# A change to a kernel

A Trainium2 kernel in raw Bass. Each change is traced through the code before it is run; then its result is given, and at the end why.

## The inputs

From the reference program:

~~~python
kernel_name = 'mk_gnn_resnorm_d1_gnn_r32_950bf6'
~~~

The reference program's inputs, by name, type and shape:

~~~text
x: float32 [50000, 128]
src: int32 [50000]
dst: int32 [50000]
edge_attr_3: float32 [50000, 3]
edge_weight: float32 [50000]
L0_gnn_W_up0: float32 [32, 32]
L0_gnn_W_up1: float32 [32, 32]
L0_gnn_mlp_w0: float32 [8, 64]
L0_gnn_mlp_b0: float32 [64]
L0_gnn_mlp_w1: float32 [64, 64]
L0_gnn_mlp_b1: float32 [64]
L0_gnn_mlp_w2: float32 [64, 128]
L0_gnn_mlp_b2: float32 [128]
L0_gnn_W_out0: float32 [64, 32]
L0_gnn_W_out1: float32 [64, 32]
~~~

## The kernel

This version passes the check below. Parts that the changes do not touch are left out, as marked.

~~~python
from contextlib import ExitStack
import concourse.bass as bass
from concourse import mybir
from concourse.alu_op_type import AluOpType as ALU
F32 = mybir.dt.float32
I32 = mybir.dt.int32
ACT = mybir.ActivationFunctionType
AX_X = mybir.AxisListType.X
P = 128
N = 50000
E = 50000
D = 128
MUL = 32
NB = 8
HID = 64
AVG = 16.0
EPS = 1e-5
G = 4
ROWE = G * P
UNITS = -(-E // ROWE)
FULL = E // ROWE
TILES = UNITS * G
PAIRS = UNITS // 2
LAG = 4
STATS_AFTER = 4
NORM_AFTER = STATS_AFTER + 1
RATE = 2 / 3
PRE = 7
DENSE_FROM = 3
SPARE = 3 * P
MIDW = 9 * MUL
ROWS = 13
CHUNK = P * ROWS
CHUNKS = N // CHUNK
REST = N - CHUNKS * CHUNK
PIECE = 2500
PIECES = N // PIECE
ROUNDS = 3
SSTEPS = 5 + 3 * ROUNDS
RSQRT_BITS = float(0x5f3759df)
assert UNITS % 2 == 0 and LAG % 2 == 0 and UNITS <= P and FULL == UNITS - 1 and FULL >= 96
assert CHUNKS % 2 == 0 and N % PIECE == 0 and REST <= P
def bass_gnn(nc, x, src, dst, edge_vec, edge_len, W_up0, W_up1, w0, b0, w1, b1, w2, b2, W_out0, W_out1, out):
    acc = nc.dram_tensor("acc", (N + SPARE, D), F32, kind="Internal").ap()
    ctx = ExitStack()
    with ctx:
        def sb(name, shape, dt=F32):
            return ctx.enter_context(nc.sbuf_tensor(name, shape, dt))
        def psum(name, shape):
            return ctx.enter_context(nc.psum_tensor(name, shape, F32))
        def sem(name):
            return ctx.enter_context(nc.semaphore(name))
        ident = sb("ident", [P, P])
        backward = sb("backward", [P, P])
        earlier = sb("earlier", [P, P])
        dump_row = sb("dump_row", [P, 2], I32)
        dump_rowf = sb("dump_rowf", [P, 2])
        zeros = sb("zeros", [P, SPARE // P, D])
        centers = sb("centers", [P, NB])
        up_raw = sb("up_raw", [P, D])
        up = sb("up", [P, D])
        mlp0 = sb("mlp0", [G * NB, 2, 2 * HID])
        mlp1 = sb("mlp1", [2 * HID, 2 * HID])
        mlp2 = sb("mlp2", [2 * HID, 2, D])
        start = sb("start", [HID, 2])
        bias0 = sb("bias0", [2 * HID, 1])
        bias1 = sb("bias1", [2 * HID, 1])
        bias2 = sb("bias2", [P, D])
        out_raw = sb("out_raw", [P, 2, 2 * MUL])
        outw = sb("outw", [P, 2, 2 * MUL])
        src_raw = sb("src_raw", [UNITS, G, P], I32)
        dst_raw = sb("dst_raw", [UNITS, G, P], I32)
# ... lines 73 to 83 left out
        pieces = sb("pieces", [1, UNITS])
# ... lines 85 to 87 left out
        scatter_orders = sb("scatter_orders", [1, UNITS], I32)
# ... lines 89 to 97 left out
        gap_all = sb("gap_all", [P, UNITS, G])
        index = sb("index", [P, UNITS + LAG, 2, G], I32)
        vec_all = sb("vec_all", [P, TILES, 3])
        vec_sq = sb("vec_sq", [P, TILES, 3])
        norm = sb("norm", [P, TILES])
        len_all = sb("len_all", [P, TILES])
        len_clip = sb("len_clip", [P, TILES])
        basis_all = sb("basis_all", [P, TILES, NB])
        index_now = sb("index_now", [P, 2, 2, G], I32)
        sender = sb("sender", [P, 2, G, D])
        basis = sb("basis", [P, 2, G * NB])
        dst_now = sb("dst_now", [P, 2, G])
        basisT = sb("basisT", [G * NB, 2, P])
        senderT = sb("senderT", [P, 2, G * P])
        hid0 = sb("hid0", [2 * HID, 2, 2 * P])
        hid1 = sb("hid1", [2 * HID, 2, 2 * P])
        same = sb("same", [P, 2, G, P])
# ... lines 115 to 142 left out
        cleared = sem("cleared")
        consts = sem("consts")
        loaded = sem("loaded")
        edges_in = sem("edges_in")
        edges_f32 = sem("edges_f32")
        tile_ends = sem("tile_ends")
        planes = sem("planes")
        ends_ps = sem("ends_ps")
        act_planes = sem("act_planes")
        acc_init = sem("acc_init")
        spare_rows = sem("spare_rows")
        table_step = sem("table_step")
        tables = sem("tables")
        dve_pre = sem("dve_pre")
        act_pre = sem("act_pre")
        dump_ready = sem("dump_ready")
        prepared = sem("prepared")
        spans_ready = sem("spans_ready")
        weights = sem("weights")
        zeroed = sem("zeroed")
        index_in = sem("index_in")
        pool_staged = sem("pool_staged")
        pool_passed = sem("pool_passed")
        gathered = [sem(f"gathered{b}") for b in range(2)]
# ... lines 167 to 198 left out
        WEIGHT_DMAS = 1 + 3 + G + 2 + 2 + 4 + 1 + 4
        SPANS = [(0, 4 * G), (4 * G, TILES)]
        def load_edges(engine, arrays):
            for to, v, w in arrays:
                flat = v if w == 1 else v.rearrange("e c -> (e c)")
                rows = to[:, :, :].rearrange("r q p -> r (q p)") if w == 1 else to[:, :, :, :].rearrange("r q p c -> r (q p c)")
                engine.dma_start(rows[0:96, :], flat[0:96 * ROWE * w].rearrange("(r e) -> r e", r=96)
                                 ).then_inc(edges_in, 16)
            engine.wait_ge(cleared, 4)
            for to, v, w in arrays:
                flat = v if w == 1 else v.rearrange("e c -> (e c)")
                rows = to[:, :, :].rearrange("r q p -> r (q p)") if w == 1 else to[:, :, :, :].rearrange("r q p c -> r (q p c)")
                for r0, r1 in ((96, FULL), (FULL, UNITS)):
                    n = (min(E, r1 * ROWE) - r0 * ROWE) * w
                    engine.dma_start(rows[r0:r1, 0:n // (r1 - r0)],
                                     flat[r0 * ROWE * w:r0 * ROWE * w + n].rearrange("(r e) -> r e", r=r1 - r0)
                                     ).then_inc(edges_in, 16)
        def column(v):
            return v.rearrange("(k a) -> k a", a=1)
        def wide(a, axis, n):
            a = a.unsqueeze(axis)
            shape = list(a.shape)
            shape[axis] = n
            return a.broadcast_to(shape)
        def turns(a, w):
            return a.rearrange("p (j w) (q r) -> p w q j r", w=2, r=2)[:, w]
        def row_tiles(a, w):
            return a[:, 2 * w:2 * w + 2, 0:UNITS].rearrange("p q (j r) -> p q j r", r=2)
        @block.sync
        def _(sp):
            load_edges(sp, [(dst_raw, dst, 1), (vec_raw, edge_vec, 3)])
            sp.wait_ge(zeroed, 1)
            sp.dma_start(acc[N:N + SPARE, :].rearrange("(p k) d -> p k d", p=P), zeros[:, :, :]).then_inc(spare_rows, 16)
            for k in range(PIECES):
                if k >= 1:
                    sp.wait_ge(acc_init, 16 * k)
                rows = slice(N - (k + 1) * PIECE, N - k * PIECE)
                to, of = (a[rows, :].rearrange("n d -> (n d)").rearrange("(p f) -> p f", p=P) for a in (acc, x))
                sp.dma_start(to, of).then_inc(acc_init, 16)
            sp.wait_ge(acc_init, 16 * PIECES)
            sp.wait_ge(tables, 1)
            def load(h, b):
                c = 2 * h + b
                sp.wait_ge(stats_ready, c + 1)
                sp.wait_ge(normed_ready, c + 1)
                sp.dma_start(total[:, bass.ds(2 * (h % 2) + b, 1), :, :].rearrange("p b r d -> p (b r d)"),
                             acc[bass.ds(N - CHUNK - c * CHUNK, CHUNK), :].rearrange("(p r) d -> p (r d)", p=P)
                             ).then_inc(total_in[b], 16)
            def landed(j):
                for b in range(2):
                    for i in range(2, G):
                        sp.wait_ge(scattered[b][i], 16 * j + 16)
            def store(h, b):
                c = 2 * h + b
                sp.wait_ge(normed_ready, c + 5)
                sp.dma_start(out[bass.ds(N - CHUNK - c * CHUNK, CHUNK), :].rearrange("(p r) d -> p (r d)", p=P),
                             normed[:, b, :, :].rearrange("p r d -> p (r d)")).then_inc(stored[b], 16)
            def orders_of(at):
                order = sp.value_load(dense_orders[0:1, bass.ds(at, 1)], min_val=0, max_val=2 * CHUNKS - 2)
                return [(order // 4, b, (order // 2 if b else order) % 2) for b in range(2)]
            def pair(j, stores=True):
                if stores:
                    for h, b, now in orders_of(j + 1):
                        with sp.If(now):
                            store(h, b)
                for h, b, now in orders_of(j + NORM_AFTER):
                    with sp.If(now):
                        landed(j)
                        load(h, b)
            with sp.Fori(0, PAIRS - 1) as j:
                pair(j)
            pair(PAIRS - 1, stores=False)
            landed(PAIRS - 1)
            done = sp.value_load(done_count[0:1, 0:1], min_val=0, max_val=CHUNKS - 1)
            with sp.If(done % 2):
                load(done // 2, 1)
            with sp.If(CHUNKS - 1 - done):
                with sp.Fori((done + 1) // 2, CHUNKS // 2) as h:
                    for b in range(2):
                        load(h, b)
            sp.wait_ge(stats_ready, CHUNKS + 1)
            sp.wait_ge(normed_ready, CHUNKS + 1)
            sp.dma_start(total[0:REST, CHUNKS % 4, 0, :], acc[0:REST, :]).then_inc(total_in[0], 16)
            for b in range(2):
                sp.wait_ge(stored[b], 16 * (CHUNKS // 2 + 2 - b))
        @block.gpsimd
        def _(pool):
            pool.memset(src_raw[96:UNITS, :, :], 0).then_inc(cleared, 1)
            pool.iota(dst_raw[96:UNITS, :, :], [[0, G], [1, P]], base=N + 2 * P, channel_multiplier=0).then_inc(cleared, 1)
            pool.memset(len_raw[96:UNITS, :, :], 0.0).then_inc(cleared, 1)
            pool.memset(vec_raw[96:UNITS, :, :, :], 0.0).then_inc(cleared, 1)
            pool.wait_ge(cleared, 4)
            pool.iota(dump_row[:, :], [[P, 2]], base=N, channel_multiplier=1).then_inc(cleared, 1)
            for a in (up_raw[:, :], mlp0[:, :, :], mlp1[:, :], mlp2[:, :, :]):
                pool.memset(a, 0.0)
            pool.memset(out_raw[:, :, :], 0.0).then_inc(consts, 1)
            for k in range(NB):
                pool.memset(centers[:, k:k + 1], k / (NB - 1))
            pool.memset(ident[:, :], 0.0)
            pool.memset(backward[:, :], 0.0)
            pool.iota(by_index[:, :], [[1, PAIRS]], base=0, channel_multiplier=0,
                      allow_small_or_imprecise_dtypes=True)
            pool.memset(final[:, :], 0.0)
            pool.memset(dense_orders[:, :], 0)
            pool.memset(meet[:, :], 0.0)
            for a in least:
                pool.memset(a[:, :], float(N))
            pool.memset(earlier[:, :], 1.0).then_inc(consts, 1)
            pool.wait_ge(consts, 2)
            pool.affine_select(out=ident[:, :], in_=ident[:, :], compare_op=ALU.not_equal, fill=1.0,
                               base=0, pattern=[[-1, P]], channel_multiplier=1).then_inc(consts, 1)
            pool.affine_select(out=backward[:, :], in_=backward[:, :], compare_op=ALU.not_equal, fill=1.0,
                               base=1 - UNITS, pattern=[[1, P]], channel_multiplier=1).then_inc(consts, 1)
            pool.affine_select(out=earlier[:, :], in_=earlier[:, :], compare_op=ALU.is_gt, fill=0.0,
                               base=0, pattern=[[-1, P]], channel_multiplier=1).then_inc(consts, 1)
            def stage(s, b, gathers=True, scatters=True, reused=True):
                if reused:
                    pool.wait_ge(gathered[b], 8 * G * ((min(s, UNITS) if isinstance(s, int) else s) - b))
                if scatters:
                    pool.wait_ge(rows_ready, s - LAG + 1)
                first, last = (0 if gathers else 1), (2 if scatters else 1)
                pool.tensor_copy(index_now[:, b, first:last, :], index[:, bass.ds(s, 1), first:last, :]
                                 .rearrange("p s a i -> p (s a) i")).then_inc(pool_staged, 1)
            def step(s, b, gathers=True, scatters=True, reused=True, loop=True, following=None):
                v, c = s - LAG, (b + LAG) % 2
                if scatters:
                    order = pool.value_load(scatter_orders[0:1, bass.ds(v, 1)], min_val=0, max_val=4 * PIECES)
                    pool.wait_ge(acc_init, 16 * (order // 4) + 16)
                    meets = [order % 2] + (G - 1) * [(order // 2) % 2]
                pool.wait_ge(pool_staged, s + 1)
                if gathers and reused:
                    pool.wait_ge(senderT_ps, s - 1)
                if scatters:
                    pool.wait_ge(msg_ready, v + 1)
                pool.sem_inc(pool_passed, 1)
                for i in range(G):
                    if gathers:
                        pool.indirect_dma_start(sender[:, b, i, :], None, x,
                                                bass.IndirectOffsetOnAxis(ap=index_now[:, b, 0, i:i + 1], axis=0)
                                                ).then_inc(gathered[b], 16)
                    if scatters:
                        if i >= 1:
                            before = scattered[c][i - 1], 8 * (v - c) + 16
                        else:
                            before = scattered[1 - c][G - 1], 8 * (v - c) + 16 * c
                        if i >= 2:
                            pool.wait_ge(scattered[c][i - 2], 8 * (v - c) + 16)
                        elif loop:
                            pool.wait_ge(scattered[1 - c][G - 2 + i], 8 * (v - c) + 16 * c)
                        if loop:
                            pool.wait_ge(before[0], before[1] - 16 + 16 * meets[i])
                        elif i >= 1 or s > LAG:
                            pool.wait_ge(*before)
                        pool.sem_inc(pool_passed, 1)
                        pool.indirect_dma_start(acc, bass.IndirectOffsetOnAxis(ap=index_now[:, b, 1, i:i + 1], axis=0),
                                                msg[:, c, i, :], None, compute_op=ALU.add
                                                ).then_inc(scattered[c][i], 16)
                    if i == 1 and following is not None:
                        stage(s + 1, 1 - b, **following)
# ... lines 358 to 373 left out
        def _(pe):
            pe.wait_ge(consts, 5)
            pe.wait_ge(edges_f32, 1)
            pe.wait_ge(edges_in, 16 * 12)
# ... lines 378 to 381 left out
            for c, to in enumerate(ps_vec):
                for q in range(G):
                    mm = pe.transpose(to[:, q, 0:UNITS], vec_raw[:, q, :, c], backward[0:UNITS, 0:UNITS])
                mm.then_inc(planes, 1)
            pe.wait_ge(tile_ends, 2)
            for a, to in ((low_raw, ps_low), (high_raw, ps_high)):
                for q in range(G):
                    mm = pe.transpose(to[0:1, q, 0:UNITS], a[:, q:q + 1], backward[0:UNITS, 0:UNITS])
                mm.then_inc(ends_ps, 1)
            pe.wait_ge(weights, 5)
            pe.wait_ge(act_planes, 4)
            pe.wait_ge(prepared, 3)
            pe.wait_ge(index_in, 1)
            pe.wait_ge(loaded, 16 * WEIGHT_DMAS)
            def turn(u, k):
                b = k % 2
                pe.wait_ge(basis_staged, u + 1)
                if k >= 1:
                    pe.wait_ge(hid1_ready, u)
                pe.transpose(ps_hid[0:G * NB, 2, :], basis[:, b, :], ident[:, :]).then_inc(basisT_ps, 1)
                if k >= 1:
                    pe.wait_ge(same_ready, u)
# ... lines 404 to 418 left out
            def hidden1(u, k):
                pe.wait_ge(hid0_ready, u + 1)
                pe.matmul(ps_hid[:, 2:4, :], mlp1[:, :], hid0[:, k % 2, :], start=True, stop=True
                          ).then_inc(hid1_ps, 1)
# ... lines 423 to 448 left out
            def project_out(v, k):
# ... lines 450 to 458 left out
                mm.then_inc(msg_ps, 1)
            def unit(u, k, following=True, tail=False):
                if not tail:
                    hidden0(u, k)
                    project_up(u, k)
                if k >= 1:
                    sums(u - 1, k - 1, 0)
                if not tail:
                    hidden1(u, k)
                if k >= 1:
                    sums(u - 1, k - 1, 1)
                if not tail:
                    radial(u, k)
                if following and not tail:
                    turn(u + 1, k + 1)
                if k >= 1:
                    project_out(u - 1, k - 1)
# ... lines 476 to 478 left out
            with pe.Fori(1, PAIRS - 1) as j:
                for k in range(2):
                    unit(2 * j + k, 4 + k)
            unit(UNITS - 2, UNITS - 2)
            unit(UNITS - 1, UNITS - 1, following=False)
            unit(UNITS, UNITS, tail=True)
        @block.scalar
        def _(act):
            load_edges(act, [(src_raw, src, 1), (len_raw, edge_len, 1)])
            act.wait_ge(consts, 1)
            act.dma_start(up_raw[0:MUL, 0:MUL], W_up0).then_inc(loaded, 16)
            for c in range(3):
                rows = up_raw[MUL + c:MUL + c + 3 * (MUL - 1) + 1:3, MUL * (c + 1):MUL * (c + 2)]
                act.dma_start(rows, W_up1).then_inc(loaded, 16)
            for i in range(G):
                act.dma_start(mlp0[NB * i:NB * (i + 1), i // 2, HID * (i % 2):HID * (i % 2 + 1)], w0
                             ).then_inc(loaded, 16)
            for s in range(2):
                half = slice(HID * s, HID * (s + 1))
                act.dma_start(mlp1[half, half], w1).then_inc(loaded, 16)
                act.dma_start(mlp2[half, s, :], w2).then_inc(loaded, 16)
                act.dma_start(bias0[half, :], column(b0)).then_inc(loaded, 16)
                act.dma_start(bias1[half, :], column(b1)).then_inc(loaded, 16)
            act.dma_start(bias2[:, :], b2.partition_broadcast(P)).then_inc(loaded, 16)
            for b in range(2):
                act.dma_start(start[:, b:b + 1], column(b0)).then_inc(stored[b], 16)
            for h in range(2):
                for k in range(2):
                    w = W_out0 if h == 0 and k == 0 else W_out1
                    act.dma_start(out_raw[2 * MUL * k:2 * MUL * (k + 1), h, MUL * k:MUL * (k + 1)], w
                                 ).then_inc(loaded, 16)
            len_units = len_all[:, :].rearrange("p (v i) -> p v i", i=G)
            vec_units = vec_all[:, :, :].rearrange("p (v i) c -> p v i c", i=G)
            for k, (a, to) in enumerate([(ps_len, len_units)] + [(ps_vec[c], vec_units[:, :, :, c]) for c in range(3)]):
                act.wait_ge(planes, 3 + k)
                for w in range(2):
                    mm = act.copy(turns(to, w), row_tiles(a, w))
                mm.then_inc(act_planes, 1)
            def prepare(n):
                t0, t1 = SPANS[n]
                act.wait_ge(dve_pre, PRE * n + 2)
                act.activation(basis_all[:, t0:t1, :], basis_all[:, t0:t1, :], ACT.Square, scale=float(NB - 1)
                               ).then_inc(act_pre, 1)
                act.wait_ge(act_pre, 3 * n + 1)
                act.activation(basis_all[:, t0:t1, :], basis_all[:, t0:t1, :], ACT.Exp, scale=-0.5
                               ).then_inc(act_pre, 1)
                act.wait_ge(dve_pre, PRE * n + 5)
                act.activation(norm[:, t0:t1], norm[:, t0:t1], ACT.Sqrt).then_inc(act_pre, 1)
            prepare(0)
            act.wait_ge(loaded, 16 * WEIGHT_DMAS)
            act.mul(up[:, :], up_raw[:, :], MUL ** -0.5).then_inc(weights, 1)
            by = 1.0 / (AVG * (2 * MUL) ** 0.5)
            for k in range(4):
                for h in range(2):
                    rows = slice(MUL * k, MUL * (k + 1))
                    y = 3 ** 0.5 if k == 2 or (k == 0 and h == 1) else 1.0
                    mm = act.mul(outw[rows, h, :], out_raw[rows, h, :], by * y)
                mm.then_inc(weights, 1)
            def stage(u, k):
                b = k % 2
# ... lines 539 to 545 left out
            def msg_out(v, k):
                b = k % 2
                act.wait_ge(msg_ps, v + 1)
                if k >= 2:
                    for i in range(2, G):
                        act.wait_ge(scattered[b][i], 8 * (v - b))
                act.copy(msg[:, b, :, 0:MUL], ps_msg[:, :, 0:MUL])
                act.copy(msg[:, b, :, MUL:D].rearrange("p i (k c) -> p i c k", c=3),
                         ps_msg[:, :, MUL:D].rearrange("p i (c k) -> p i c k", c=3)).then_inc(msg_ready, 1)
            def turned(u, k, stage_next=True):
                b = k % 2
                act.wait_ge(basisT_ps, u + 1)
                act.copy(basisT[:, b, :], ps_hid[0:G * NB, 2, :]).then_inc(basisT_ready, 1)
                act.wait_ge(senderT_ps, u + 1)
                act.copy(senderT[:, b, :], ps_sT[:, :]).then_inc(senderT_ready, 1)
                if stage_next:
                    stage(u + 2, k)
            def unit(u, k, tail=False):
                b = k % 2
                if not tail:
                    act.wait_ge(hid0_ps, u + 1)
                    act.activation(hid0[:, b, :], ps_hid[:, 0:2, :].rearrange("p q e -> p (q e)"), ACT.Silu,
                                   bias=bias0[:, :]).then_inc(hid0_ready, 1)
                if k >= 1:
                    sums_out(u - 1, k - 1, 0)
                if not tail:
                    act.wait_ge(hid1_ps, u + 1)
                    act.activation(hid1[:, b, :], ps_hid[:, 2:4, :].rearrange("p q e -> p (q e)"), ACT.Silu,
                                   bias=bias1[:, :]).then_inc(hid1_ready, 1)
                if k >= 1:
                    sums_out(u - 1, k - 1, 1)
                if not tail and not (isinstance(u, int) and u + 1 >= UNITS):
                    turned(u + 1, k + 1, stage_next=not isinstance(u, int) or u + 3 < UNITS)
                if k >= 1:
                    msg_out(u - 1, k - 1)
            act.wait_ge(prepared, 4)
            act.wait_ge(spans_ready, 2)
            act.sem_inc(stats_ready, 2)
            act.sem_inc(normed_ready, 4)
            def normalise(h, b, part, rows=ROWS, parts=P, store=False):
                c = 2 * h + b
                if part == 0:
                    act.wait_ge(shift_ready, c + 1)
                    act.wait_ge(stored[b], 16 * h + 16)
                quarter = bass.ds(2 * (h % 2) + b, 1)
                half = (rows + 1) // 2
                for r in (range(half, rows) if part else range(half)):
                    mm = act.activation(normed[0:parts, b, r, :],
                                        total[0:parts, quarter, r, :].rearrange("p b d -> p (b d)"), ACT.Identity,
                                        scale=rstd[0:parts, b, r:r + 1], bias=shift[0:parts, b, r:r + 1])
                if part == 0 and rows > 1:
                    return
                mm.then_inc(normed_ready, 1)
                if not store:
                    return
                act.wait_ge(normed_ready, c + 5)
                if parts == P:
                    to = out[bass.ds(N - CHUNK - c * CHUNK, CHUNK), :].rearrange("(p r) d -> p (r d)", p=P)
                    act.dma_start(to, normed[:, b, :, :].rearrange("p r d -> p (r d)")).then_inc(stored[b], 16)
                else:
                    act.dma_start(out[0:parts, :], normed[0:parts, b, 0, :]).then_inc(stored[b], 16)
            def pair(j, k):
                order = act.value_load(dense_orders[0:1, bass.ds(j, 1)], min_val=0, max_val=2 * CHUNKS - 2)
                for part in range(2):
                    unit(2 * j + part, k + part)
                    for b in range(2):
                        with act.If((order // 2 if b else order) % 2):
                            normalise(order // 4, b, part)
            stage(0, 0)
            stage(1, 1)
            turned(0, 0)
            unit(0, 0)
            prepare(1)
            act.wait_ge(spans_ready, 4)
            unit(1, 1)
            act.wait_ge(tables, 1)
            with act.Fori(1, PAIRS - 2) as j:
                pair(j, 4)
            for j in range(PAIRS - 2, PAIRS):
                pair(j, 2 * j)
            unit(UNITS, UNITS, tail=True)
            done = act.value_load(done_count[0:1, 2:3], min_val=0, max_val=CHUNKS - 1)
            with act.If(done % 2):
                for part in range(2):
                    normalise(done // 2, 1, part, store=True)
# ... lines 631 to 637 left out
        def _(dve):
# ... lines 639 to 642 left out
            dve.wait_ge(edges_f32, 1)
            dve.tensor_reduce(low_raw[:, :], dst_rawf[:, :, :], AX_X, ALU.min).then_inc(tile_ends, 1)
            dve.tensor_reduce(high_raw[:, :], dst_rawf[:, :, :], AX_X, ALU.max).then_inc(tile_ends, 1)
            dve.wait_ge(planes, 1)
            for w in range(2):
# ... lines 648 to 663 left out
            dve.tensor_tensor(gap_all[:, :, :].rearrange("p v (h r) -> p (v h) r", r=2),
                              wide(dump_rowf[:, :], 1, TILES // 2),
                              dst_all[:, :, :].rearrange("p v (h r) -> p (v h) r", r=2), ALU.subtract
                              ).then_inc(prepared, 1)
            def prepare(n):
                t0, t1 = SPANS[n]
                tiles, first = slice(t0, t1), PRE * n
                dve.tensor_scalar(len_clip[:, tiles], len_all[:, tiles], 0.0, 1.0, ALU.max, ALU.min
                                  ).then_inc(dve_pre, 1)
                dve.wait_ge(dve_pre, first + 1)
                dve.tensor_tensor(basis_all[:, tiles, :], wide(len_clip[:, tiles], 2, NB),
                                  wide(centers[:, :], 1, t1 - t0), ALU.subtract).then_inc(dve_pre, 1)
                dve.tensor_scalar(len_all[:, tiles], len_all[:, tiles], 1.0, NB ** 0.5, ALU.is_le, ALU.mult
                                  ).then_inc(dve_pre, 1)
                dve.tensor_tensor(vec_sq[:, tiles, :], vec_all[:, tiles, :], vec_all[:, tiles, :], ALU.mult
                                  ).then_inc(dve_pre, 1)
                dve.wait_ge(dve_pre, first + 4)
                dve.tensor_reduce(norm[:, tiles], vec_sq[:, tiles, :], AX_X, ALU.add).then_inc(dve_pre, 1)
                dve.wait_ge(act_pre, 3 * n + 2)
                dve.tensor_tensor(basis_all[:, tiles, :], basis_all[:, tiles, :], wide(len_all[:, tiles], 2, NB),
                                  ALU.mult).then_inc(spans_ready, 1)
                dve.wait_ge(act_pre, 3 * n + 3)
                dve.tensor_scalar(norm[:, tiles], norm[:, tiles], 1e-12, None, ALU.add).then_inc(dve_pre, 1)
                dve.wait_ge(dve_pre, first + 6)
                dve.reciprocal(norm[:, tiles], norm[:, tiles]).then_inc(dve_pre, 1)
                dve.wait_ge(dve_pre, first + 7)
                dve.tensor_tensor(vec_all[:, tiles, :], vec_all[:, tiles, :], wide(norm[:, tiles], 2, 3), ALU.mult
                                  ).then_inc(spans_ready, 1)
            dve.wait_ge(act_planes, 4)
            prepare(0)
            dve.wait_ge(spans_ready, 2)
            dve.wait_ge(loaded, 16 * WEIGHT_DMAS)
            def equal_receivers(u, k):
                b = k % 2
                dst_col = dst_all[:, bass.ds(u, 1), :].rearrange("p v i -> p (v i)")
                dve.wait_ge(dst_ps, u + 1)
                if k >= 2:
                    dve.wait_ge(sum_ps[1], u - 1)
                dve.tensor_tensor(same[:, b, :, :], ps_dst[:, :, :], wide(dst_col, 2, P), ALU.is_equal
                                  ).then_inc(same_ready, 1)
                dve.wait_ge(same_ready, u + 1)
                for i in range(G):
                    mm = dve.tensor_tensor_reduce(junk[:, b, i, :], same[:, b, i, :], earlier[:, :], 1.0, 0.0,
                                                  ALU.mult, ALU.add, count[:, b, i:i + 1])
                mm.then_inc(counted, 1)
            def receiver_rows(u, k, step):
                b = k % 2
                if step == 0:
                    dve.wait_ge(counted, u + 1)
                    dve.scalar_tensor_tensor(out=rowf[:, b, :], in0=count[:, b, :], scalar=1.0,
                                             in1=gap_all[:, bass.ds(u, 1), :].rearrange("p v i -> p (v i)"),
                                             op0=ALU.min, op1=ALU.mult).then_inc(rowf_ready, 1)
                else:
                    dve.wait_ge(rowf_ready, u + 1)
                    dve.tensor_tensor(index[:, bass.ds(u + LAG, 1), 1, :].rearrange("p s i -> p (s i)"),
                                      rowf[:, b, :], dst_all[:, bass.ds(u, 1), :].rearrange("p v i -> p (v i)"),
                                      ALU.add).then_inc(rows_ready, 1)
            def products(u, k):
                b = k % 2
# ... lines 723 to 727 left out
                dve.wait_ge(wts_ps, u + 1)
                dve.tensor_tensor(w, ps_wts[:, :, :], wide(bias2[:, :], 1, G), ALU.add).then_inc(wts_ready, 1)
                dve.wait_ge(up_ps, u + 1)
                dve.tensor_tensor(pj, v, wide(y, 3, MUL), ALU.mult).then_inc(dve_step, 1)
                receiver_rows(u, k, 0)
                dve.wait_ge(wts_ready, u + 1)
# ... lines 734 to 744 left out
                dve.tensor_tensor(md[:, :, MUL:2 * MUL], w[:, :, 3 * MUL:D], dot[:, b, :, :], ALU.mult
                                  ).then_inc(mid_ready, 1)
            def unit(u, k, following=True):
                products(u, k)
                if following:
                    equal_receivers(u + 1, k + 1)
            def make_orders():
                steps = [0]
                def link(ins):
                    steps[0] += 1
                    ins.then_inc(table_step, 1)
                    dve.wait_ge(table_step, steps[0])
                lo, hi = (a[:, :, :].rearrange("p v i -> p (v i)") for a in (low, high))
                by_unit = meet[:, :].rearrange("p (v i) -> p v i", i=G)
                link(dve.tensor_tensor(meet[:, 1:TILES], hi[:, 0:TILES - 1], lo[:, 1:TILES], ALU.is_ge))
                link(dve.tensor_tensor(meet_too[:, 1:TILES], hi[:, 1:TILES], lo[:, 0:TILES - 1], ALU.is_ge))
                link(dve.tensor_tensor(meet[:, 1:TILES], meet[:, 1:TILES], meet_too[:, 1:TILES], ALU.mult))
                link(dve.tensor_reduce(meet_unit[:, :], by_unit[:, :, 1:G], AX_X, ALU.max))
                link(dve.tensor_reduce(pieces[:, :], high[:, :, :], AX_X, ALU.max))
                link(dve.tensor_scalar(piece_int[:, :], pieces[:, :], -(PIECE - 1) / 2, 1.0 / PIECE, ALU.add, ALU.mult))
                link(dve.tensor_copy(pieces[:, :], piece_int[:, :]))
                link(dve.tensor_scalar(pieces[:, :], pieces[:, :], float(PIECES - 1), 4.0, ALU.min, ALU.mult))
                link(dve.scalar_tensor_tensor(out=orders[:, :], in0=meet_unit[:, :], scalar=2.0, in1=pieces[:, :],
                                              op0=ALU.mult, op1=ALU.add))
                link(dve.tensor_tensor(scatter_orders[:, :], orders[:, :], by_unit[:, :, 0], ALU.add))
                link(dve.tensor_reduce(least[0][:, 0:UNITS], low[:, :, :], AX_X, ALU.min))
                link(dve.tensor_copy(least[1][:, 0:UNITS], least[0][:, 1:UNITS + 1]))
                now, reach = 1, 1
                link(dve.tensor_scalar(least[0][:, 0:UNITS], least[1][:, 0:UNITS], float(N), None, ALU.min))
                now = 0
                while reach < UNITS:
                    link(dve.tensor_tensor(least[1 - now][:, 0:UNITS], least[now][:, 0:UNITS],
                                           least[now][:, reach:UNITS + reach], ALU.min))
                    now, reach = 1 - now, 2 * reach
                by_pair = least[now][:, 0:UNITS].rearrange("p (j b) -> p j b", b=2)[:, :, 1]
                link(dve.tensor_scalar(final_int[:, :], by_pair, -(CHUNK - 1) / 2, 1.0 / CHUNK, ALU.add, ALU.mult))
                link(dve.tensor_copy(rising[:, :], final_int[:, :]))
                link(dve.tensor_scalar(rising[:, :], rising[:, :], float(CHUNKS - 1), None, ALU.min))
                link(dve.memset(rising[:, 0:DENSE_FROM], 0.0))
                link(dve.scalar_tensor_tensor(out=least[0][:, P:P + PAIRS], in0=by_index[:, :], scalar=-RATE,
                                              in1=rising[:, :], op0=ALU.mult, op1=ALU.add))
                now, reach = 0, 1
                while reach < PAIRS:
                    link(dve.tensor_tensor(least[1 - now][:, P:P + PAIRS], least[now][:, P:P + PAIRS],
                                           least[now][:, P - reach:P + PAIRS - reach], ALU.min))
                    now, reach = 1 - now, 2 * reach
                link(dve.scalar_tensor_tensor(out=least[now][:, P:P + PAIRS], in0=by_index[:, :], scalar=RATE,
                                              in1=least[now][:, P:P + PAIRS], op0=ALU.mult, op1=ALU.add))
                link(dve.tensor_scalar(final_int[:, :], least[now][:, P:P + PAIRS], -0.4, None, ALU.add))
                link(dve.tensor_copy(final[:, 1:1 + PAIRS], final_int[:, :]))
                for k, after in enumerate((0, STATS_AFTER, NORM_AFTER)):
                    dve.tensor_copy(done_count[:, k:k + 1], final[:, PAIRS - after:PAIRS - after + 1])
                link(dve.tensor_tensor(fresh[:, :], final[:, 1:1 + PAIRS], final[:, 0:PAIRS], ALU.subtract))
                link(dve.tensor_scalar(rising[:, :], final[:, 1:1 + PAIRS], -1.0, 0.0, ALU.add, ALU.max))
                link(dve.tensor_scalar(final_int[:, :], rising[:, :], -0.5, 0.5, ALU.add, ALU.mult))
                link(dve.tensor_copy(half_chunk[:, :], final_int[:, :]))
                link(dve.scalar_tensor_tensor(out=rising[:, :], in0=half_chunk[:, :], scalar=-2.0, in1=rising[:, :],
                                              op0=ALU.mult, op1=ALU.add))
                link(dve.scalar_tensor_tensor(out=fresh[:, :], in0=rising[:, :], scalar=1.0, in1=fresh[:, :],
                                              op0=ALU.add, op1=ALU.mult))
                dve.scalar_tensor_tensor(out=dense_orders[:, NORM_AFTER:NORM_AFTER + PAIRS], in0=half_chunk[:, :],
                                         scalar=4.0, in1=fresh[:, :], op0=ALU.mult, op1=ALU.add).then_inc(tables, 1)
                dve.wait_ge(tables, 1)
            def moments(h, b, rows=ROWS, parts=P):
                c = 2 * h + b
                quarter = bass.ds(2 * (h % 2) + b, 1)
# ... lines 811 to 813 left out
                mm.then_inc(stats_ready, 1)
            def statistics(h, b, rows=ROWS, parts=P):
                c = 2 * h + b
                st = stats[0:parts, 0:rows, :]
# ... lines 818 to 823 left out
                dve.tensor_tensor(vr, st[:, :, 2], st[:, :, 5], ALU.add)
                dve.tensor_tensor(hg, st[:, :, 1], st[:, :, 4], ALU.subtract).then_inc(stat_step, 1)
                dve.wait_ge(stat_step, step + 1)
                dve.scalar_tensor_tensor(out=gs, in0=hg, scalar=0.25, in1=hg, op0=ALU.mult, op1=ALU.mult)
                dve.tensor_scalar(vr, vr, 1.0 / D, EPS, ALU.mult, ALU.add).then_inc(stat_step, 1)
                dve.wait_ge(stat_step, step + 2)
                dve.tensor_tensor(vr, vr, gs, ALU.add).then_inc(stat_step, 1)
                dve.wait_ge(stat_step, step + 3)
                dve.tensor_scalar(bt, vr.bitcast(I32), 1, None, ALU.logical_shift_right).then_inc(stat_step, 1)
                dve.wait_ge(stat_step, step + 4)
                dve.wait_ge(normed_ready, c + 3)
                dve.tensor_scalar(rs.bitcast(I32), bt, -1.0, RSQRT_BITS, ALU.mult, ALU.add).then_inc(stat_step, 1)
                for k in range(ROUNDS):
                    dve.wait_ge(stat_step, step + 5 + 3 * k)
# ... lines 838 to 847 left out
            def pair(j, k, last=False):
                order = dve.value_load(dense_orders[0:1, bass.ds(j + NORM_AFTER - STATS_AFTER, 1)], min_val=0,
                                       max_val=2 * CHUNKS - 2)
                for part in range(2):
                    unit(2 * j + part, k + part, following=part == 0 or not last)
                    for b in range(2):
                        with dve.If((order // 2 if b else order) % 2):
                            (statistics if part else moments)(order // 4, b)
            equal_receivers(0, 0)
            unit(0, 0)
            prepare(1)
            dve.wait_ge(spans_ready, 4)
            unit(1, 1)
            make_orders()
            with dve.Fori(1, PAIRS - 1) as j:
                pair(j, 4)
            pair(PAIRS - 1, UNITS - 2, last=True)
            done = dve.value_load(done_count[0:1, 1:2], min_val=0, max_val=CHUNKS - 1)
            with dve.If(done % 2):
                moments(done // 2, 1)
                statistics(done // 2, 1)
            with dve.If(CHUNKS - 1 - done):
                with dve.Fori((done + 1) // 2, CHUNKS // 2) as h:
                    for b in range(2):
# ... lines 872 to 875 left out
_INS = ['x', 'src', 'dst', 'edge_attr_3', 'edge_weight', 'L0_gnn_W_up0', 'L0_gnn_W_up1', 'L0_gnn_mlp_w0',
        'L0_gnn_mlp_b0', 'L0_gnn_mlp_w1', 'L0_gnn_mlp_b1', 'L0_gnn_mlp_w2', 'L0_gnn_mlp_b2', 'L0_gnn_W_out0',
        'L0_gnn_W_out1']
def kernel(**inputs):
# ... lines 880 to 885 left out
    for name in _INS:
        a = _np.ascontiguousarray(inputs[name])
        arrays[f"in_{name}_dram"] = a
        args.append(nc.dram_tensor(f"in_{name}_dram", a.shape, _mybir.dt.from_np(a.dtype), kind="ExternalInput").ap())
    args.append(nc.dram_tensor("out_0_dram", (N, D), F32, kind="ExternalOutput").ap())
# ... lines 891 to 894 left out
~~~

## The check

Each version is built for the chip and then run in the instruction-level simulator with its race detector on. The run must end, and the outputs must be finite and agree with the reference within bounds. A version can fail by a data race, a semaphore race, a deadlock, NaN or inf, wrong values, a read of memory that it has not written, or a refusal by the build. The simulator fills memory that was never written with NaN and refuses most reads of bytes that still belong to an earlier tile. The race detector takes semaphore waits and drains, with what follows from them, as order. Queue order serves between TensorE's matmuls and transposes, except in the row-tile case below; on another engine it does not order a compute instruction's write after an earlier compute instruction's read, whatever the distance. It also counts as data races, when nothing orders them, two engines on one PSUM bank and 32-partition quadrant, reads included; two matmuls from different row tiles of one tiling mode into one bank and quadrant; and two Pool instructions in which different Q7 cores both read or both write the same 16 partitions, the cores being counted from each operand's start partition. A wait on an engine's compute instruction covers its earlier compute instructions. Most reads of SBUF or PSUM bytes last written under another tensor's name are refused, padding included.

## Change 1, to the kernel above

~~~diff
--- before.py
+++ after.py
@@ -25,6 +25,8 @@
 STATS_AFTER = 4
 NORM_AFTER = STATS_AFTER + 1
 RATE = 2 / 3
+PIECES_FAST = 10
+FAR = 100.0
 PRE = 7
 DENSE_FROM = 3
 SPARE = 3 * P
@@ -39,7 +41,7 @@
 SSTEPS = 5 + 3 * ROUNDS
 RSQRT_BITS = float(0x5f3759df)
 assert UNITS % 2 == 0 and LAG % 2 == 0 and UNITS <= P and FULL == UNITS - 1 and FULL >= 96
-assert CHUNKS % 2 == 0 and N % PIECE == 0 and REST <= P
+assert NORM_AFTER >= STATS_AFTER + 1 and NORM_AFTER >= 2 and CHUNKS % 2 == 0 and N % PIECE == 0 and REST <= P
 def bass_gnn(nc, x, src, dst, edge_vec, edge_len, W_up0, W_up1, w0, b0, w1, b1, w2, b2, W_out0, W_out1, out):
     acc = nc.dram_tensor("acc", (N + SPARE, D), F32, kind="Internal").ap()
     ctx = ExitStack()
@@ -56,9 +58,10 @@
         dump_row = sb("dump_row", [P, 2], I32)
         dump_rowf = sb("dump_rowf", [P, 2])
         zeros = sb("zeros", [P, SPARE // P, D])
-        centers = sb("centers", [P, NB])
+        minus_k = sb("minus_k", [P, NB])
         up_raw = sb("up_raw", [P, D])
         up = sb("up", [P, D])
+        mlp0_raw = sb("mlp0_raw", [G * NB, 2, 2 * HID])
         mlp0 = sb("mlp0", [G * NB, 2, 2 * HID])
         mlp1 = sb("mlp1", [2 * HID, 2 * HID])
         mlp2 = sb("mlp2", [2 * HID, 2, D])
@@ -101,6 +104,7 @@
         vec_sq = sb("vec_sq", [P, TILES, 3])
         norm = sb("norm", [P, TILES])
         len_all = sb("len_all", [P, TILES])
+        beyond = sb("beyond", [P, TILES])
         len_clip = sb("len_clip", [P, TILES])
         basis_all = sb("basis_all", [P, TILES, NB])
         index_now = sb("index_now", [P, 2, 2, G], I32)
@@ -157,7 +161,7 @@
         act_pre = sem("act_pre")
         dump_ready = sem("dump_ready")
         prepared = sem("prepared")
-        spans_ready = sem("spans_ready")
+        directions_ready = sem("directions_ready")
         weights = sem("weights")
         zeroed = sem("zeroed")
         index_in = sem("index_in")
@@ -229,9 +233,30 @@
             load_edges(sp, [(dst_raw, dst, 1), (vec_raw, edge_vec, 3)])
             sp.wait_ge(zeroed, 1)
             sp.dma_start(acc[N:N + SPARE, :].rearrange("(p k) d -> p k d", p=P), zeros[:, :, :]).then_inc(spare_rows, 16)
+            sp.wait_ge(consts, 1)
+            sp.dma_start(up_raw[0:MUL, 0:MUL], W_up0).then_inc(loaded, 16)
+            for c in range(3):
+                rows = up_raw[MUL + c:MUL + c + 3 * (MUL - 1) + 1:3, MUL * (c + 1):MUL * (c + 2)]
+                sp.dma_start(rows, W_up1).then_inc(loaded, 16)
+            for i in range(G):
+                sp.dma_start(mlp0_raw[NB * i:NB * (i + 1), i // 2, HID * (i % 2):HID * (i % 2 + 1)], w0
+                             ).then_inc(loaded, 16)
+            for s in range(2):
+                half = slice(HID * s, HID * (s + 1))
+                sp.dma_start(mlp1[half, half], w1).then_inc(loaded, 16)
+                sp.dma_start(mlp2[half, s, :], w2).then_inc(loaded, 16)
+                sp.dma_start(bias0[half, :], column(b0)).then_inc(loaded, 16)
+                sp.dma_start(bias1[half, :], column(b1)).then_inc(loaded, 16)
+            sp.dma_start(bias2[:, :], b2.partition_broadcast(P)).then_inc(loaded, 16)
+            for h in range(2):
+                for k in range(2):
+                    w = W_out0 if h == 0 and k == 0 else W_out1
+                    sp.dma_start(out_raw[2 * MUL * k:2 * MUL * (k + 1), h, MUL * k:MUL * (k + 1)], w
+                                 ).then_inc(loaded, 16)
             for k in range(PIECES):
-                if k >= 1:
-                    sp.wait_ge(acc_init, 16 * k)
+                ahead = 2 if k < PIECES_FAST else 1
+                if k >= ahead:
+                    sp.wait_ge(acc_init, 16 * (k - ahead + 1))
                 rows = slice(N - (k + 1) * PIECE, N - k * PIECE)
                 to, of = (a[rows, :].rearrange("n d -> (n d)").rearrange("(p f) -> p f", p=P) for a in (acc, x))
                 sp.dma_start(to, of).then_inc(acc_init, 16)
@@ -289,11 +314,11 @@
             pool.memset(vec_raw[96:UNITS, :, :, :], 0.0).then_inc(cleared, 1)
             pool.wait_ge(cleared, 4)
             pool.iota(dump_row[:, :], [[P, 2]], base=N, channel_multiplier=1).then_inc(cleared, 1)
-            for a in (up_raw[:, :], mlp0[:, :, :], mlp1[:, :], mlp2[:, :, :]):
+            for a in (up_raw[:, :], mlp0_raw[:, :, :], mlp1[:, :], mlp2[:, :, :]):
                 pool.memset(a, 0.0)
             pool.memset(out_raw[:, :, :], 0.0).then_inc(consts, 1)
             for k in range(NB):
-                pool.memset(centers[:, k:k + 1], k / (NB - 1))
+                pool.memset(minus_k[:, k:k + 1], float(-k))
             pool.memset(ident[:, :], 0.0)
             pool.memset(backward[:, :], 0.0)
             pool.iota(by_index[:, :], [[1, PAIRS]], base=0, channel_multiplier=0,
@@ -388,7 +413,7 @@
                 for q in range(G):
                     mm = pe.transpose(to[0:1, q, 0:UNITS], a[:, q:q + 1], backward[0:UNITS, 0:UNITS])
                 mm.then_inc(ends_ps, 1)
-            pe.wait_ge(weights, 5)
+            pe.wait_ge(weights, 6)
             pe.wait_ge(act_planes, 4)
             pe.wait_ge(prepared, 3)
             pe.wait_ge(index_in, 1)
@@ -485,28 +510,8 @@
         @block.scalar
         def _(act):
             load_edges(act, [(src_raw, src, 1), (len_raw, edge_len, 1)])
-            act.wait_ge(consts, 1)
-            act.dma_start(up_raw[0:MUL, 0:MUL], W_up0).then_inc(loaded, 16)
-            for c in range(3):
-                rows = up_raw[MUL + c:MUL + c + 3 * (MUL - 1) + 1:3, MUL * (c + 1):MUL * (c + 2)]
-                act.dma_start(rows, W_up1).then_inc(loaded, 16)
-            for i in range(G):
-                act.dma_start(mlp0[NB * i:NB * (i + 1), i // 2, HID * (i % 2):HID * (i % 2 + 1)], w0
-                             ).then_inc(loaded, 16)
-            for s in range(2):
-                half = slice(HID * s, HID * (s + 1))
-                act.dma_start(mlp1[half, half], w1).then_inc(loaded, 16)
-                act.dma_start(mlp2[half, s, :], w2).then_inc(loaded, 16)
-                act.dma_start(bias0[half, :], column(b0)).then_inc(loaded, 16)
-                act.dma_start(bias1[half, :], column(b1)).then_inc(loaded, 16)
-            act.dma_start(bias2[:, :], b2.partition_broadcast(P)).then_inc(loaded, 16)
             for b in range(2):
                 act.dma_start(start[:, b:b + 1], column(b0)).then_inc(stored[b], 16)
-            for h in range(2):
-                for k in range(2):
-                    w = W_out0 if h == 0 and k == 0 else W_out1
-                    act.dma_start(out_raw[2 * MUL * k:2 * MUL * (k + 1), h, MUL * k:MUL * (k + 1)], w
-                                 ).then_inc(loaded, 16)
             len_units = len_all[:, :].rearrange("p (v i) -> p v i", i=G)
             vec_units = vec_all[:, :, :].rearrange("p (v i) c -> p v i c", i=G)
             for k, (a, to) in enumerate([(ps_len, len_units)] + [(ps_vec[c], vec_units[:, :, :, c]) for c in range(3)]):
@@ -516,9 +521,11 @@
                 mm.then_inc(act_planes, 1)
             def prepare(n):
                 t0, t1 = SPANS[n]
-                act.wait_ge(dve_pre, PRE * n + 2)
-                act.activation(basis_all[:, t0:t1, :], basis_all[:, t0:t1, :], ACT.Square, scale=float(NB - 1)
-                               ).then_inc(act_pre, 1)
+                act.wait_ge(dve_pre, PRE * n + 3)
+                for k in range(NB):
+                    mm = act.activation(basis_all[:, t0:t1, k], len_clip[:, t0:t1], ACT.Square, scale=float(NB - 1),
+                                        bias=minus_k[:, k:k + 1])
+                mm.then_inc(act_pre, 1)
                 act.wait_ge(act_pre, 3 * n + 1)
                 act.activation(basis_all[:, t0:t1, :], basis_all[:, t0:t1, :], ACT.Exp, scale=-0.5
                                ).then_inc(act_pre, 1)
@@ -527,6 +534,7 @@
             prepare(0)
             act.wait_ge(loaded, 16 * WEIGHT_DMAS)
             act.mul(up[:, :], up_raw[:, :], MUL ** -0.5).then_inc(weights, 1)
+            act.mul(mlp0[:, :, :], mlp0_raw[:, :, :], NB ** 0.5).then_inc(weights, 1)
             by = 1.0 / (AVG * (2 * MUL) ** 0.5)
             for k in range(4):
                 for h in range(2):
@@ -579,7 +587,7 @@
                 if k >= 1:
                     msg_out(u - 1, k - 1)
             act.wait_ge(prepared, 4)
-            act.wait_ge(spans_ready, 2)
+            act.wait_ge(act_pre, 2)
             act.sem_inc(stats_ready, 2)
             act.sem_inc(normed_ready, 4)
             def normalise(h, b, part, rows=ROWS, parts=P, store=False):
@@ -616,10 +624,11 @@
             turned(0, 0)
             unit(0, 0)
             prepare(1)
-            act.wait_ge(spans_ready, 4)
-            unit(1, 1)
+            act.wait_ge(act_pre, 5)
+            for u in range(1, 4):
+                unit(u, u)
             act.wait_ge(tables, 1)
-            with act.Fori(1, PAIRS - 2) as j:
+            with act.Fori(2, PAIRS - 2) as j:
                 pair(j, 4)
             for j in range(PAIRS - 2, PAIRS):
                 pair(j, 2 * j)
@@ -670,28 +679,29 @@
                 tiles, first = slice(t0, t1), PRE * n
                 dve.tensor_scalar(len_clip[:, tiles], len_all[:, tiles], 0.0, 1.0, ALU.max, ALU.min
                                   ).then_inc(dve_pre, 1)
-                dve.wait_ge(dve_pre, first + 1)
-                dve.tensor_tensor(basis_all[:, tiles, :], wide(len_clip[:, tiles], 2, NB),
-                                  wide(centers[:, :], 1, t1 - t0), ALU.subtract).then_inc(dve_pre, 1)
-                dve.tensor_scalar(len_all[:, tiles], len_all[:, tiles], 1.0, NB ** 0.5, ALU.is_le, ALU.mult
+                dve.tensor_scalar(beyond[:, tiles], len_all[:, tiles], 1.0, FAR, ALU.is_gt, ALU.mult
+                                  ).then_inc(dve_pre, 1)
+                dve.wait_ge(dve_pre, first + 2)
+                dve.tensor_tensor(len_clip[:, tiles], len_clip[:, tiles], beyond[:, tiles], ALU.add
                                   ).then_inc(dve_pre, 1)
                 dve.tensor_tensor(vec_sq[:, tiles, :], vec_all[:, tiles, :], vec_all[:, tiles, :], ALU.mult
                                   ).then_inc(dve_pre, 1)
                 dve.wait_ge(dve_pre, first + 4)
                 dve.tensor_reduce(norm[:, tiles], vec_sq[:, tiles, :], AX_X, ALU.add).then_inc(dve_pre, 1)
-                dve.wait_ge(act_pre, 3 * n + 2)
-                dve.tensor_tensor(basis_all[:, tiles, :], basis_all[:, tiles, :], wide(len_all[:, tiles], 2, NB),
-                                  ALU.mult).then_inc(spans_ready, 1)
+            def directions(n):
+                t0, t1 = SPANS[n]
+                tiles, first = slice(t0, t1), PRE * n
                 dve.wait_ge(act_pre, 3 * n + 3)
                 dve.tensor_scalar(norm[:, tiles], norm[:, tiles], 1e-12, None, ALU.add).then_inc(dve_pre, 1)
                 dve.wait_ge(dve_pre, first + 6)
                 dve.reciprocal(norm[:, tiles], norm[:, tiles]).then_inc(dve_pre, 1)
                 dve.wait_ge(dve_pre, first + 7)
                 dve.tensor_tensor(vec_all[:, tiles, :], vec_all[:, tiles, :], wide(norm[:, tiles], 2, 3), ALU.mult
-                                  ).then_inc(spans_ready, 1)
+                                  ).then_inc(directions_ready, 1)
+                dve.wait_ge(directions_ready, n + 1)
             dve.wait_ge(act_planes, 4)
             prepare(0)
-            dve.wait_ge(spans_ready, 2)
+            directions(0)
             dve.wait_ge(loaded, 16 * WEIGHT_DMAS)
             def equal_receivers(u, k):
                 b = k % 2
@@ -856,10 +866,12 @@
             equal_receivers(0, 0)
             unit(0, 0)
             prepare(1)
-            dve.wait_ge(spans_ready, 4)
             unit(1, 1)
             make_orders()
-            with dve.Fori(1, PAIRS - 1) as j:
+            unit(2, 2)
+            directions(1)
+            unit(3, 3)
+            with dve.Fori(2, PAIRS - 1) as j:
                 pair(j, 4)
             pair(PAIRS - 1, UNITS - 2, last=True)
             done = dve.value_load(done_count[0:1, 1:2], min_val=0, max_val=CHUNKS - 1)
~~~

### Trace

1. The hunks, in order:
- Constants PIECES_FAST=10 and FAR=100, and a longer assert.
- SBUF: `centers` becomes `minus_k`. `mlp0_raw` and `beyond` are new.
- Semaphore `spans_ready` becomes `directions_ready`.
- SP: weight DMAs move here on `loaded`, and the `acc_init` loop gets `ahead`.
- Pool: memsets of `mlp0_raw` and `minus_k`.
- PE: `weights` 5 becomes 6.
- ACT: weight DMAs removed, Square reads `len_clip` with a bias, an `mlp0` scaling is added, waits become `act_pre` 2 and 5, and units 1 to 3 are unrolled.
- DVE: `prepare` is split, `directions` is added, and units 2 and 3 are unrolled.

2. Constants and space. NORM_AFTER=5 and STATS_AFTER=4 satisfy the assert. E=50000 and ROWE=512 give UNITS=98, FULL=97, TILES=392, PAIRS=49. `mlp0_raw` costs 1024 bytes per partition and `beyond` 1568. Growth is small, and the total cannot be formed from the printed lines.

3. `loaded` count. SP issues 1 + 3 + 4 + 8 + 1 + 4 = 21 DMAs, and WEIGHT_DMAS = 1+3+4+2+2+4+1+4 = 21. Every printed wait asks for 16*21, the whole total, so only all of them can meet it. The targets are zeroed by Pool before `consts` 1, which SP waits for. Pool needs only `cleared` to get there, so no cycle arises.

4. `mlp0`. ACT writes it whole from `mlp0_raw` after `loaded`, scaled by NB**0.5. Zero blocks stay zero. The `weights` increments are `up` 1, `mlp0` 1 and `outw` 4, six in all, which matches PE's `pe.wait_ge(weights, 6)`.

5. Does ACT read `minus_k` ordered after its memsets, now that its `consts` wait is gone? The memsets precede the `earlier` memset that raises `consts` to 2. PE waits `consts` 5 before its transposes, and ACT waits `planes` 3 to 6 before `prepare(0)`. The order follows through PE. The [P,1] fp32 SBUF bias is a legal ACTIVATE operand.

6. Arithmetic. Before, the basis was exp(-0.5*(7*(x-k/7))^2) times (len<=1)*sqrt(8). Now it is exp(-0.5*(7x-k)^2), with sqrt(8) moved into the first linear weight. For len>1, x=101, the square is near 490000 and exp of about -245000 gives 0. Nothing overflows. Bias `b0` is not scaled in either version.

7. `dve_pre`, n=0: clip 1, beyond 2, add 3, vec_sq 4, reduce 5, then `directions` 6 and 7. Later n=1 gives 8 to 14. The clip-and-add pair is guarded by `first + 2`. ACT waits 3 (then 10) before Square and 5 (then 12) before Sqrt. ACT's `act_pre` goes 1, 2, 3 and then 4, 5, 6. The waits on 2 and 5 cover Exp, and DVE waits 3 and 6 for Sqrt. All agree.

8. Use of span 1. SPANS[0] covers units 0 to 3. On ACT, `turned(0)` stages unit 2, `unit(0)` stages 3, and `unit(1)` stages 4 after `prepare(1)` and `act_pre` 5. On DVE, `directions(1)` precedes unit 3 and waits for its own result, while unit 4 starts the loop at j=2. Units 2 and 3 touch span 0 only. `products` is partly left out, but its printed indices do not contradict this.

9. Could the unrolling deadlock? DVE finishes `prepare(1)` right after `unit(0)` without an ACT wait. ACT's `prepare(1)` needs only that, so `act_pre` 6 arrives before ACT `unit(1)`. DVE's `directions(1)`, after unit 2, therefore finds it set. ACT waits `tables` after unit 3, and DVE raised it before unit 2. No cycle is present.

10. Skipped chunk work. ACT no longer reads `dense_orders[1]`, and DVE no longer reads `dense_orders[2]` for j=1. DVE writes orders from column NORM_AFTER=5, and Pool zeroed the earlier ones, so nothing was scheduled there. ACT unit 3 calls `msg_out(2, 2)` with the wait 8*(2-0)=16, right for the second use of b=0. Unit 2 calls `msg_out(1, 1)`, whose earlier threshold was 0.

11. The `acc_init` loop. PIECES = 20, and every DMA does `.then_inc(acc_init, 16)`. Before, k waited for 16*k, so one DMA was in flight. Now:
- k=0: no wait.
- k=1: `ahead`=2, no wait. Two DMAs are in flight on one semaphore.
- k=2: waits `16 * (2 - 2 + 1)` = 16 with DMAs 0 and 1 both issued.
- k=5: waits 64 with DMAs 0 to 4 issued, so 80 is possible.
- k=9: waits 128 with DMAs 0 to 8 issued, so 144 is possible.
- k=10: `ahead`=1, waits 160 with ten issued, a full total.
- k=19: waits 304, a full total.

12. Does something order DMA 0's increments before DMA 1's? Both come from SP, and no wait stands between them. The Trainium skill, on DMA bandwidth and descriptors, states that completion is not FIFO per issuing engine. It adds that two in-flight DMAs sharing a semaphore can let a wait for 16·(k+1) pass before DMA k has fully landed, because the later DMA's early completions fill the count. The wait on 16 at k=2 can be met by DMA 0's sixteen, DMA 1's sixteen or a mixture. That is a wait which different increments can meet.

13. Are there dependents? Pool does `pool.wait_ge(acc_init, 16 * (order // 4) + 16)` and then scatters with add into `acc`. A unit with order//4 = 0 waits for 16 and takes piece 0, the last 2500 rows, as copied. If DMA 1 supplied some of those increments, piece 0 may still be landing, and an accumulate may overlap it. By then Pool may also be late enough for all twenty to be done, so the data consequence depends on timing. The ambiguity of the SP waits at k=2 to 9 holds on every schedule, because each is issued with two pieces outstanding as far as any wait shows. The weight DMAs ahead of the loop use another semaphore and add no order.

14. Removed waits. The old `spans_ready` waits on ACT covered DVE's basis multiply, which no longer exists. `vec_all` is read only by DVE in the printed lines, guarded by `directions_ready`. No second fault appears.

15. Weighing. The counts for `loaded`, `weights`, `dve_pre` and `act_pre` close, as do the basis values and the unrolled units. The fault that stands is `acc_init` with two unordered DMAs in flight and partial waits, certain at the SP wait for k=2. A data race on `acc` is its possible follower. The forecast is a semaphore race.

Verdict before the run: it fails with a semaphore race (chance of passing: 8 in 100).

### Result

The version failed with a semaphore race.

~~~text
SemaphoreRace: SP (I-86) waits for semaphore $109 acc_init >= 16, which can be met by SP (I-83) (incremented it to 16) and also by SP (I-84) (incremented it to 32): on hardware the wait may pass after either.
~~~

## Trying a fix

Steps 11 to 13 found it: the SP wait I-86 is k=2's `acc_init >= 16`, and I-83 and I-84 are pieces 0 and 1. Repair: one semaphore per parity, with SP raising `acc_init` in piece order, so Pool's counts keep their meaning.

~~~diff
--- before.py
+++ after.py
@@ -155,4 +155,5 @@
         act_planes = sem("act_planes")
         acc_init = sem("acc_init")
+        piece_in = [sem(f"piece_in{b}") for b in range(2)]
         spare_rows = sem("spare_rows")
         table_step = sem("table_step")
@@ -254,11 +255,17 @@
                     sp.dma_start(out_raw[2 * MUL * k:2 * MUL * (k + 1), h, MUL * k:MUL * (k + 1)], w
                                  ).then_inc(loaded, 16)
+            def pass_pieces(first, end):
+                for i in range(first, end):
+                    sp.wait_ge(piece_in[i % 2], 16 * (i // 2) + 16)
+                    sp.sem_inc(acc_init, 16)
+                return max(first, end)
+            passed = 0
             for k in range(PIECES):
                 ahead = 2 if k < PIECES_FAST else 1
-                if k >= ahead:
-                    sp.wait_ge(acc_init, 16 * (k - ahead + 1))
+                passed = pass_pieces(passed, k - ahead + 1)
                 rows = slice(N - (k + 1) * PIECE, N - k * PIECE)
                 to, of = (a[rows, :].rearrange("n d -> (n d)").rearrange("(p f) -> p f", p=P) for a in (acc, x))
-                sp.dma_start(to, of).then_inc(acc_init, 16)
+                sp.dma_start(to, of).then_inc(piece_in[k % 2], 16)
+            pass_pieces(passed, PIECES)
             sp.wait_ge(acc_init, 16 * PIECES)
             sp.wait_ge(tables, 1)
~~~

Piece k is issued only after piece k-2 has been waited for, so each parity has one DMA in flight and every wait is for a full total. At k=10 pieces 8 and 9 are both passed; the last call brings `acc_init` to 320. Pool then sees only SP's ordered increments. The cost is two semaphores and reliance on `sem_inc` carrying SP's earlier waits. A hidden second fault in left-out lines remains possible, but the printed counts close. Chance of passing: 88 in 100.

The patched version passed the check.

The run confirms that two parity semaphores, with SP raising `acc_init` in piece order, clear the check; the version was not run on a chip. The patch cures the fault and keeps two pieces in flight below `PIECES_FAST`. It gives up the DMAs' direct signal to Pool: a landed piece counts only once SP passes its wait. `sp.wait_ge(acc_init, 16 * PIECES)` now follows SP's own increments and adds nothing.

## Why change 1 failed

The deciding rule is in the Trainium skill's page on DMA bandwidth and descriptors: two DMAs in flight on one semaphore can fill each other's count. Before the change, each SP wait in the loop asked for 16*k, all that had been issued, so each piece's increments came after those of the piece before, and Pool's smaller counts were sound too. A chip would be exposed too: Pool's wait can pass while a piece is landing, and its accumulating scatter into `acc` can then lose data (not run).

The trace in hindsight. The forecast was right, by the right cause; steps 11 and 12 decided it. Step 3 is false in "The targets are zeroed by Pool before `consts` 1": Pool clears `up_raw`, `mlp0_raw`, `mlp1`, `mlp2` and `out_raw`, but not `bias0`, `bias1` or `bias2`, which the DMAs fill whole. Step 8 rested partly on left-out lines of `products` and of ACT's `stage`. Step 13's "two pieces outstanding" is exact at k=2 only: a mixture can meet that wait, so from k=3 on more than two pieces may still be landing. Step 14 is false in that `directions_ready` guards the printed reads that name `vec_all`: those reads, for `vec_sq` and in `directions`, come before the increment for their span, and any reads that it guards name `vec_all` only in left-out lines. The first result settles the SP ambiguity at k=2, but does not show the data race on `acc` that step 13 calls timing-dependent. In the patched version Pool's count rises only after SP has waited for each piece in turn, pieces 8 and 9 included, so that doubt is removed.

To carry over. When a change lets more DMAs run ahead on one semaphore, check at every wait, including other engines' waits and the trip where the depth changes, that the value cannot be reached with a later DMA's increments standing in for those of a DMA that the wait is meant to cover.
